# A change to a kernel

A Trainium2 kernel in raw Bass. Each change is traced through the code before it is run; then its result is given, and at the end why.

## The inputs

From the reference program:

~~~python
kernel_name = 'mk_pixart_seq_d2_seqx_r4_b3f794'
~~~

The reference program's inputs, by name, type and shape:

~~~text
x: float32 [2, 1024, 256]
cond_1024: float32 [2, 256]
ctx_1024: float32 [2, 154, 256]
L0_xcond_ln_gamma: float32 [256]
L0_xcond_ln_beta: float32 [256]
L0_xcond_Wq: float32 [256, 256]
L0_xcond_Wk: float32 [256, 256]
L0_xcond_Wv: float32 [256, 256]
L0_xcond_router_W: float32 [768, 3]
L0_xcond_router_b: float32 [3]
L0_xcond_e_w1: float32 [3, 768, 512]
L0_xcond_e_b1: float32 [3, 512]
L0_xcond_e_w2: float32 [3, 512, 256]
L0_xcond_e_b2: float32 [3, 256]
L0_xcond_gate_w1: float32 [768, 256]
L0_xcond_gate_b1: float32 [256]
L0_xcond_gate_w2: float32 [256, 256]
L0_xcond_gate_b2: float32 [256]
L0_xcond_out_w: float32 [256, 256]
L0_xcond_out_b: float32 [256]
L1_xcond_Wq: float32 [256, 256]
L1_xcond_bq: float32 [256]
L1_xcond_Wkv: float32 [256, 512]
L1_xcond_bkv: float32 [512]
L1_xcond_Wp: float32 [256, 256]
L1_xcond_bp: float32 [256]
L1_xcond_Wss_q: float32 [256, 512]
L1_xcond_bss_q: float32 [512]
L1_xcond_Wss_kv: float32 [256, 512]
L1_xcond_bss_kv: float32 [512]
~~~

## The kernel

This version passes the check below. Parts that the changes do not touch are left out, as marked.

~~~python
from contextlib import ExitStack
import concourse.bass as bass
from concourse import mybir
F32 = mybir.dt.float32
F32R = mybir.dt.float32r
ALU = mybir.AluOpType
ACT = mybir.ActivationFunctionType
AX = mybir.AxisListType
P = 128
BATCH, SEQ, D, CTX = 2, 1024, 256, 154
KC = D // P
TILE = 256
NSUB = TILE // P
TPB = SEQ // TILE
NT = BATCH * TPB
TAIL = CTX - P
EXPERTS, RH = 3, 512
ZCOLS = D + EXPERTS * RH
UCOLS = 256
NU = ZCOLS // UCOLS
HEADS, DH = 16, D // 16
PAIRS = HEADS // 2
GROUPS = HEADS // 4
STACK = 96
KROWS = STACK + 4
BROWS = STACK + 4
# ... lines 27 to 30 left out
ERING = 6
# ... lines 32 to 40 left out
C_ID, C_HEAD, C_ROW, C_PAIR, C_GROUP, C_SIGN, C_LOW, C_SEL = 0, 128, 130, 134, 136, 141, 142, 143
C_VEC = 151
BCOLS = 16
MROWS = STACK
# ... lines 45 to 47 left out
NCONST = C_RB + 4
def slot_heads():
    return [2 * (g + GROUPS * (i // 2)) + i % 2 for g in range(GROUPS) for i in range(4)]
def shape_constants(np):
# ... lines 52 to 58 left out
    c[STACK:KROWS, C_PAIR] = (1, 0, 1, 0)
    c[STACK:KROWS, C_PAIR + 1] = (0, 1, 0, 1)
# ... lines 61 to 63 left out
    c[STACK:BROWS, C_SIGN] = (-1, 1, 1, 1)
    for i in range(PAIRS):
        c[(i, 32 + i), C_SEL + i] = 1
    c[64:STACK, C_LOW] = 1
    c[STACK + 1, C_LOW] = 1
    return c
def packed(np, v):
# ... lines 71 to 82 left out
    contexts = np.zeros((BATCH, P, KC, 160), np.float32)
    tokens = np.zeros((P, BATCH, 2, D), np.float32)
    for b in range(BATCH):
# ... lines 86 to 108 left out
STEPS = {
# ... lines 110 to 137 left out
    "scalar": {
# ... lines 139 to 152 left out
        "att": ["e0", "e1"],
        "route": ["pm", "pd"],
        "logit": ["ex"],
        "z": ["t"],
        "h": ["h"],
        "gate": ["g"],
        "xhat": ["xh"],
        "qx": ["x0", "x1"],
        "query": ["q0", "q1"],
        "row": ["h"],
        "score": ["e"],
        "raw": ["v"],
# ... lines 165 to 171 stand in the diff
        "vt": ["l"],
        "w2": ["l"],
        "cb": ["cb"],
        "silu": ["sc"],
        "group": ["b"],
        "mod": ["mod"],
        "bq": ["bq"],
        "keyn": ["var"],
        "key": ["k", "kh", "kl", "v", "vt"],
        "ln": ["var"],
        "att": ["t"],
        "prob": ["r"],
# ... lines 184 to 201 left out
    "gpsimd": {
        "setup2": ["fill", "ones"],
# ... lines 204 to 214 left out
        "zero": ["h", "l0", "l1"],
# ... lines 216 to 283 left out
SETUP = {
# ... lines 285 to 290 left out
    "fill": (120.23, 120.27, 120.77, 120.82, 121.09, 121.76, 121.98, 127.05, 127.63, 128.86, 129.54, 129.71, 131.45, 131.47),
    "sel": 114.7, "unstack": 105, "bias2": (26.4, 26.7), "zero": 102.7,
# ... lines 293 to 295 left out
def schedule():
# ... lines 297 to 302 left out
    for name in ("setup", "load", "warm"):
# ... lines 304 to 321 left out
    for name in ("zero", "sel", "unstack"):
# ... lines 323 to 325 left out
    for i in range(FILLS):
        place(SETUP["fill"][i], ("fill", i))
    for t in range(NT):
# ... lines 329 to 349 left out
        for c in range(PAIRS):
# ... lines 351 to 375 left out
INSTANCE = {
# ... lines 377 to 381 left out
    "evac": lambda t, j: EXPERTS * t + j - 1, "most": lambda t, u: NSUB * PAIRS * t + u,
# ... lines 383 to 388 left out
def build(nc, a, out):
    with ExitStack() as ctx:
        def sem(name):
            return ctx.enter_context(nc.semaphore(name))
        def psum(name, shape):
            return ctx.enter_context(nc.psum_tensor(name, shape, F32))
        Z = psum("hidden_banks", [P, 2, 512])
        O = psum("token_bank", [P, 512])
        H = psum("head_bank", [P, 512])
        S = psum("score_banks", [P, MRING, 512])
# ... lines 399 to 402 left out
        def put(name, shape, dt=F32, offset=None):
            size = 4
            for n in shape[1:]:
                size *= n
            o = at[0] if offset is None else offset
            if offset is None:
                at[0] += (size + 31) // 32 * 32
            return nc.alloc_sbuf_tensor_at(name, shape, dt, offset=o)
# ... lines 411 to 417 left out
                start += (size + 31) // 32 * 32
            return made + [start]
        CN = put("constants", [P, NCONST])
        ident = CN[:, C_ID:C_ID + P]
        GAM, BET, BQ0, BK = (CN[:, C_VEC + i:C_VEC + i + KC] for i in (V_GAMMA, V_BETA, V_BQ, V_BK))
        CO = CN[:, C_VEC + V_COND:C_VEC + V_COND + BATCH * KC].rearrange("p (b k) -> p k b", k=KC)
        B2T = CN[:, C_VEC + V_B2:C_VEC + V_B2 + EXPERTS * KC].rearrange("p (e k) -> p k e", k=KC)
        BSS = CN[:, C_VEC + V_BSS:C_VEC + V_BSS + 8]
        RW = CN[:, C_RW:C_RW + 18].rearrange("p (k e) -> p k e", e=EXPERTS)
        RB = CN[:, C_RB:C_RB + EXPERTS]
        weights_at = at[0]
        WNh = put("hidden_w_high", [P, KC, ZCOLS], F32R)
# ... lines 430 to 436 stand in the diff
        GWh = put("gate_out_high", [P, KC, D], F32R)
        GWl = put("gate_out_low", [P, KC, D], F32R)
        WQh = put("query_w_high", [P, KC, D], F32R)
        WQl = put("query_w_low", [P, KC, D], F32R)
        WPh = put("proj_w_high", [P, GROUPS, D], F32R)
        WPl = put("proj_w_low", [P, GROUPS, D], F32R)
        A = put("score_w", [P, BATCH, KC, CTX + EXPERTS])
# ... lines 444 to 450 stand in the diff
        BSEL = put("bias_rows", [P, 2 + EXPERTS], F32R)
        columns_at = at[0]
        B2G = put("second_bias_columns", [P, KC, P])
        COT = put("condition_silu", [P, KC, BATCH])
        MOD = put("modulation", [P, 8, BATCH])
        BQ = put("query_bias", [P, KC, BATCH])
        HALF = put("minus_half", [P, NSUB])
        ST0 = put("stats0", [P, NSUB, 6])
        MV0 = put("mean_var0", [P, NSUB, 2])
        RS0 = put("rstd0", [P, NSUB])
        ST1 = put("stats1", [P, NSUB, 6])
        MV1 = put("mean_var1", [P, NSUB, 2])
        RS1 = put("rstd1", [P, NSUB])
        SF1 = put("shift1", [P, NSUB])
        TC = put("condition_tanh", [P, KC, BATCH])
# ... lines 466 to 480 left out
        LT = [put(f"tail_rows{b}", [P, KC, 32]) for b in range(BATCH)]
# ... lines 482 to 485 left out
        keys1_at = keys_at + 4 * PAIRS * 2 * CTX
# ... lines 487 to 490 left out
        assert used1 <= keys1_at + 4 * PAIRS * 2 * CTX
# ... lines 492 to 502 left out
        NXl = put("normed_low", [P, 2, KC, TILE], F32R)
        PTh = put("probs_T_high", [P, 2, TILE], F32R)
        PTl = put("probs_T_low", [P, 2, TILE], F32R)
        PTD = put("probs_T_tail", [P, 2, TILE], F32R)
        EB = put("exps", [P, NSUB, CTX], offset=at[0])
        xhat_at = at[0]
        XH0 = put("x_hat0", [P, NSUB, D])
        NXf = put("normed", [P, KC, TILE])
        PB = put("probs", [P, NSUB, P + STACK])
        GWR, CBF, CBH, _ = run(hidden_at, [("gate_out_raw", [P, KC, D], F32), ("second_bias_full", [P, D], F32),
                                           ("second_bias_high", [P, D], F32R)])
        BR, BRH, BRL, _ = run(high_at, [("hidden_bias", [ZCOLS // BCOLS, BCOLS], F32), ("hidden_bias_high", [ZCOLS // BCOLS, BCOLS], F32R),
                                        ("hidden_bias_low", [ZCOLS // BCOLS, BCOLS], F32R)])
# ... lines 516 to 522 stand in the diff
            ("sums_spread", [P, GROUPS, TILE], F32), ("outs_high", [P, GROUPS, TILE], F32R),
            ("outs_low", [P, GROUPS, TILE], F32R)])
        SDL, AHL, ALL, _ = run(weights_at, [
            ("last_sums_spread", [P, GROUPS, TILE], F32), ("last_outs_high", [P, GROUPS, TILE], F32R),
            ("last_outs_low", [P, GROUPS, TILE], F32R)])
        DUP = put("outs_twice", [P, GROUPS, TILE], offset=outs_at - 4 * GROUPS * TILE)
        DUPL = put("last_outs_twice", [P, GROUPS, TILE], offset=weights_at + 2 * 4 * GROUPS * TILE)
        SDN, AHN, ALN, spare = run(weights_at + 4 * KC * ZCOLS, [
            ("next_sums_spread", [P, GROUPS, TILE], F32), ("next_outs_high", [P, GROUPS, TILE], F32R),
            ("next_outs_low", [P, GROUPS, TILE], F32R)])
        DUPN = put("next_outs_twice", [P, GROUPS, TILE], offset=spare - 4 * GROUPS * TILE)
        SUMF = put("last_sums_first", [P, TILE], offset=spare)
        assert spare + 4 * TILE <= weights_at + 2 * 4 * KC * ZCOLS
        QSL, RAWL, spare = run(experts_at, [
            ("last_query_stack", [STACK, PAIRS, TILE], F32R), ("last_outs_and_sums", [P, GROUPS, TILE], F32)])
# ... lines 538 to 541 left out
        NMS, SELT, SELB, after = run(weights_at + 2 * 4 * KC * ZCOLS + 4 * ZCOLS, [
            ("max_halves", [MROWS, 2, TILE], F32R), ("head_rows_of_tails", [MROWS, PAIRS // 2, P], F32R), ("head_rows", [MROWS, PAIRS], F32R)])
        assert after <= weights_at + 2 * 4 * KC * ZCOLS + 2 * 4 * ZCOLS
# ... lines 545 to 547 left out
        XH2, KX, K1, after = run(R1, [("x_hat2", [P, 2, D], F32), ("ctx_mod_T", [P, KC, 224], F32),
                                      ("keys1", [P, KC, KCOLS], F32)])
        keep = R1 + 3 * 4 * KC * TILE
        assert after <= keep
        KMH, KML, VTM, after = run(keep, [("keys1_high", [P, KC, 2, CTX], F32R), ("keys1_low", [P, KC, 2, CTX], F32R),
                                          ("tail_values", [P, D], F32)])
        assert after <= exps_at
        WPR = put("proj_w_raw", [P, GROUPS, D], offset=exps_at)
        at[0] = max(end1, end2)
        setup_at = at[0]
        CXL = put("context_tokens", [P, BATCH, 2, D])
        QL = put("queries_low", [P, KC, TILE], F32R, offset=at[0])
        WQR = put("query_w_raw", [P, KC, D])
        XH1, NMH, NML, _ = run(setup_at, [("x_hat1", [P, NSUB, D], F32), ("max_high", [HEADS, TILE], F32R),
# ... lines 562 to 570 stand in the diff
            steps_of[id(made)] = STEPS[engine][stage]
            return made
        (tensor_cv, tensor_ck, tensor_fold, tensor_vw, tensor_vt, tensor_w2, tensor_cb, tensor_mod, tensor_bq,
         tensor_keyx, tensor_key, tensor_bias2, tensor_norm, tensor_att, tensor_prob, tensor_logit, tensor_z,
         tensor_p, tensor_qx, tensor_query, tensor_most, tensor_row, tensor_score, tensor_value, tensor_proj,
         tensor_last) = (
            step_sem("tensor", s) for s in STEPS["tensor"])
        (scalar_cv, scalar_ck, scalar_fold, scalar_gsplit, scalar_unit, scalar_vw, scalar_vt, scalar_w2,
         scalar_silu, scalar_split, scalar_keyx, scalar_bias2, scalar_norm, scalar_low, scalar_att,
         scalar_route, scalar_logit, scalar_z, scalar_h, scalar_gate, scalar_xhat, scalar_qx, scalar_query,
         scalar_row, scalar_score, scalar_raw, scalar_out) = (
            step_sem("scalar", s) for s in STEPS["scalar"])
        (vector_setup, vector_bias1, vector_fold, vector_vw, vector_vt, vector_w2, vector_cb, vector_silu,
# ... lines 584 to 591 left out
        vector_results = sem("vector_results")
        gpsimd_part = sem("gpsimd_part")
        small_loaded = sem("small_loaded")
        fold_loaded = [sem(f"fold{u}_loaded") for u in range(1, NU)]
        gate_w_loaded = sem("gate_w_loaded")
        first_loaded = [sem(f"first{i}_loaded") for i in range(3)]
        bias_placed = sem("bias_placed")
        x_loaded = [sem(f"x_slot{i}_loaded") for i in range(SLOTS)]
        unit_loaded = [sem(f"unit_ring{i}_loaded") for i in range(URING)]
        hidden_bias_loaded = sem("hidden_bias_loaded")
        out_w_loaded = sem("out_w_loaded")
        broadcasts_loaded = sem("broadcasts_loaded")
        modulation_w_loaded = sem("modulation_w_loaded")
        kv_w_loaded = sem("kv_w_loaded")
        context_tokens_loaded = sem("context_tokens_loaded")
        value_b_loaded = sem("value_b_loaded")
        query_w_loaded = sem("query_w_loaded")
        proj_low_made = sem("proj_low_made")
        proj_w_loaded = sem("proj_w_loaded")
        again_loaded = [sem(f"again_ring{i}_loaded") for i in range(2)]
        keys_placed = [sem(f"keys{b}_placed") for b in range(BATCH)]
# ... lines 613 to 618 stand in the diff
                return INSTANCE[key[0]](*key[1:])
            return key[1]
        def upto(semaphore, key, step):
            names = steps_of[id(semaphore)]
            return instance(key) * len(names) + names.index(step) + 1
        ring_of = ring_users()
        class Count:
            n = 0
            def one(self):
                self.n += 1
                return 1
        for e in STEPS:
# ... lines 631 to 644 left out
        def raw(ap):
            return ap.bitcast(F32)
        def row_source(t, h):
            if t < LAST:
                return NMH[:, :], NML[:, :], HEADS
            return NMS[0:PAIRS, h, :], NMS[32:32 + PAIRS, h, :], PAIRS
# ... lines 651 to 660 left out
        def stack_of(t):
            return QSL if t == LAST else QS
# ... lines 663 to 676 left out
        def _(sp):
            def unit_load(u):
                if u >= URING:
                    sp.wait_ge(tensor_vw, upto(tensor_vw, ("vw", 0, u - URING), "m"))
                    sp.wait_ge(tensor_vt, upto(tensor_vt, ("vt", u - URING), "m"))
                    sp.wait_ge(gpsimd_unit, upto(gpsimd_unit, ("unit", u - URING), "l"))
                sp.dma_start(U[:, u % URING, :, :], a["units"][u]).then_inc(unit_loaded[u % URING], 16)
            def fold_load(u):
                sp.dma_start(W2T[:, u - 1, :, :], a["folds"][:, u - 1, :, :]).then_inc(fold_loaded[u - 1], 16)
            def load(key):
                sp.dma_start(FW0[:, :], a["first"][:, 0, :]).then_inc(first_loaded[0], 16)
                sp.dma_start(FW1[:, :], a["first"][:, 1, :]).then_inc(first_loaded[1], 16)
                sp.dma_start(CN[:, :], a["small"]).then_inc(small_loaded, 16)
                sp.dma_start(X[:, 0, :, :], tokens_of(a["x"], 0)).then_inc(x_loaded[0], 16)
# ... lines 691 to 696 stand in the diff
                        row = STACK + 2 + i
                        sp.dma_start(raw(VWD[row:row + 1, b, :]), raw(part[:, :])).then_inc(bias_placed, 16)
                unit_load(2)
                sp.dma_start(OW[:, :, :], a["out_w"]).then_inc(out_w_loaded, 16)
                sp.dma_start(GWR[:, :, :], a["gate_out"]).then_inc(gate_w_loaded, 16)
                sp.dma_start(CBF[0:32, :], a["gate_rows"]).then_inc(broadcasts_loaded, 16)
                sp.dma_start(OB[:, :], a["out_b"].partition_broadcast(P)).then_inc(broadcasts_loaded, 16)
                unit_load(3)
                fold_load(1)
                unit_load(4)
                fold_load(2)
                sp.dma_start(X[:, 1, :, :], tokens_of(a["x"], 1)).then_inc(x_loaded[1], 16)
# ... lines 709 to 720 left out
                    for u in (4, 5, 6):
                        sp.wait_ge(tensor_vw, upto(tensor_vw, ("vw", 0, u), "m"))
                        sp.wait_ge(tensor_vt, upto(tensor_vt, ("vt", u), "m"))
                        sp.wait_ge(gpsimd_unit, upto(gpsimd_unit, ("unit", u), "l"))
                    sp.dma_start(WPR[:, :, :], a["proj_w"]).then_inc(proj_w_loaded, 16)
                    return
                sp.wait_ge(tensor_mod, upto(tensor_mod, ("mod", MODS - 1), "mod"))
                for t in range(2, SLOTS):
                    sp.dma_start(X[:, t, :, :], tokens_of(a["x"], t)).then_inc(x_loaded[t], 16)
            def pair_keys(key):
                b = key[1]
                sp.wait_ge(vector_key, upto(vector_key, key, "kl"))
# ... lines 733 to 740 stand in the diff
                                     raw(part[32 * r:32 * r + 32, :, :, :])).then_inc(keys_placed[b], 16)
            def stack(key):
                t, r = key[1:]
                sp.wait_ge(vector_query, upto(vector_query, ("query", t), "q1"))
                if t == LAST:
                    sp.wait_ge(tensor_p, upto(tensor_p, ("p", LAST, NU - 1), "p"))
                elif t:
                    sp.wait_ge(tensor_score, upto(tensor_score, ("score", t - 1, 3 * r + 2), "s"))
# ... lines 749 to 754 stand in the diff
            def row(key):
                t, h = key[1:]
                if t == LAST:
                    return
                sp.wait_ge(vector_row, upto(vector_row, key, "l"))
                high, low, rows = row_source(t, h)
                for j in range(2):
                    for i, part in enumerate((high, low)):
                        dst = STACK + 2 * i + j
                        sp.dma_start(raw(QS[dst:dst + 1, :, :]), raw(part[rows // 2 * j:rows // 2 * j + rows // 2, :])).then_inc(
                            maxima_placed, 16)
            def unstack(key):
                sp.wait_ge(gpsimd_zero, upto(gpsimd_zero, key, "l1"))
                for r in range(GROUPS):
                    rows = slice(32 * r, 32 * r + 32)
                    sp.dma_start(raw(LKH[rows, :, r, :]), raw(KS[1][0:32, 2 * r:2 * r + 2, :, :].rearrange("p f j n -> p f (j n)"))).then_inc(
                        last_keys_placed, 16)
                    for f in range(KC):
                        sp.dma_start(raw(LKL[f][rows, r, :]),
                                     raw(KS[1][64:STACK, 2 * r + f, :, :].rearrange("p j n -> p (j n)"))).then_inc(last_keys_placed, 16)
# ... lines 775 to 795 left out
            parts = {"load": load, "late": late, "stack": stack, "row": row, "proj": proj, "last": last, "reload": reload, "again": again, "key": pair_keys, "unstack": unstack}
# ... lines 797 to 800 left out
        def _(act):
            def setup(key):
# ... lines 803 to 806 left out
            def context_v(key):
                b = key[1]
                act.wait_ge(tensor_cv, upto(tensor_cv, key, "v"))
                act.wait_ge(vector_setup, upto(vector_setup, ("setup", 0), "fill"))
# ... lines 811 to 825 left out
                u = key[1]
                act.wait_ge(unit_loaded[u % URING], 16 * (u // URING + 1))
                nc.scalar.copy(WNh[:, :, unit_columns(u)], U[:, u % URING, 0:KC, :]).then_inc(scalar_unit, 1)
            def gate_split(key):
                act.wait_ge(gate_w_loaded, 16)
                nc.scalar.copy(GWh[:, :, :], GWR[:, :, :]).then_inc(scalar_gsplit, 1)
            def context_w(key):
                b, u = key[1:]
                act.wait_ge(tensor_vw, upto(tensor_vw, key, "m"))
                if b:
                    act.wait_ge(tensor_z, upto(tensor_z, ("z", AGAIN, u), "z"))
                nc.scalar.copy(VWh[:, unit_columns(u)], w_bank(b, u)).then_inc(scalar_vw, 1)
# ... lines 838 to 843 stand in the diff
                    nc.scalar.copy(VWD[0:32, b, unit_columns(u)], tail).then_inc(scalar_vt, 1)
                act.wait_ge(scalar_vt, upto(scalar_vt, key, "h1"))
                nc.scalar.copy(VWD[32:64, :, unit_columns(u)], raw(VWD[0:32, :, unit_columns(u)])).then_inc(scalar_vt, 1)
            def w2(key):
                u = key[1]
                act.wait_ge(tensor_w2, upto(tensor_w2, key, "m"))
                nc.scalar.mul(W2h[:, 2 * (u - 1):2 * u, :], halves(V0[:, :]), 0.25).then_inc(scalar_w2, 1)
            def split(key):
                high, full, loaded = ((WQh, WQR, query_w_loaded), (WPh, WPR, proj_w_loaded))[key[1]]
                act.wait_ge(loaded, 16)
                nc.scalar.copy(high[:, :, :], full[:, :, :]).then_inc(scalar_split, 1)
            def expert_bias(key):
                i = key[1]
                act.wait_ge(tensor_bias2, upto(tensor_bias2, key, "m"))
                if i:
                    nc.scalar.copy(BX3[:, :], V0[:, 0:D]).then_inc(scalar_bias2, 1)
                    return
                act.wait_ge(keys_placed[1], 16 * (3 * GROUPS + 1))
                act.wait_ge(vector_key, upto(vector_key, ("key", 1), "vt"))
                nc.scalar.copy(BX[:, :, :], halves(V0[:, :])).then_inc(scalar_bias2, 1)
            def keyx(key):
                b = key[1]
                act.wait_ge(tensor_keyx, upto(tensor_keyx, key, "t"))
                act.wait_ge(vector_mod, upto(vector_mod, ("mod", MODS - 1), "mod"))
                act.wait_ge(tensor_vt, upto(tensor_vt, ("vt", NU - 1), "m"))
                act.wait_ge(gpsimd_unit, upto(gpsimd_unit, ("unit", NU - 1), "l"))
                for m in range(KC):
                    nc.scalar.activation(KX[:, m, 0:CTX], S[:, 0, 160 * m:160 * m + CTX], ACT.Identity,
                                         scale=MOD[:, 4 + m, b:b + 1], bias=MOD[:, 6 + m, b:b + 1])
                    nc.scalar.activation(KX[:, m, CTX:CTX + TAIL], S[:, 0, 160 * m + P:160 * m + CTX], ACT.Identity,
                                         scale=MOD[:, 4 + m, b:b + 1], bias=MOD[:, 6 + m, b:b + 1]).then_inc(scalar_keyx, 1)
            def norm(key):
# ... lines 876 to 894 left out
            def route(key):
# ... lines 896 to 900 left out
                nc.scalar.copy(PTD[0:STACK, t % 2, :], H[0:STACK, TILE:2 * TILE]).then_inc(scalar_route, 1)
# ... lines 902 to 970 left out
            def score(key):
                t, w = key[1:]
                if w >= ERING:
                    act.wait_ge(tensor_value, upto(tensor_value, ("value", t, (w - ERING) // 3), "v"))
# ... lines 975 to 979 left out
                nc.scalar.activation(E[:, w % ERING, :], S[:, ring_of[key][0], :], ACT.Exp).then_inc(scalar_score, 1)
# ... lines 981 to 993 left out
            parts = {"setup": setup, "silu": silu, "cv": context_v, "ck": context_k, "fold": fold, "gsplit": gate_split, "unit": unit, "vw": context_w, "vt": context_tail,
# ... lines 995 to 1001 left out
        def _(dve):
# ... lines 1003 to 1006 left out
                    v.bn_stats(stats[0:rows, s, :], source(s)[0:rows, :]).then_inc(vector_results, results.one())
                dve.wait_ge(vector_results, results.n)
                for s, rows in chunks:
                    v.bn_aggr(mean_var[0:rows, s, :], stats[0:rows, s, :]).then_inc(vector_results, results.one())
                dve.wait_ge(vector_results, results.n)
                v.tensor_scalar(mean_var[:, :, 1], mean_var[:, :, 1], EPS, None, ALU.add).then_inc(own_sem, 1)
            tokens = [(s, P) for s in range(NSUB)]
            def split_low(dst, full, high):
                return v.tensor_tensor(dst, full, raw(high), ALU.subtract)
            def setup(key):
                v.memset(PB[:, :, :], 0.0).then_inc(vector_setup, 1)
                v.memset(HALF[:, :], -0.5)
# ... lines 1019 to 1024 stand in the diff
                dve.wait_ge(vector_results, results.n)
                split_low(BRL[:, :], BR[:, :], BRH[:, :]).then_inc(vector_bias1, 1)
            def silu(key):
                dve.wait_ge(scalar_silu, upto(scalar_silu, key, "tc"))
                v.scalar_tensor_tensor(out=COT[:, :, :], in0=TC[:, :, :], scalar=1.0, in1=CO[:, :, :],
                                       op0=ALU.add, op1=ALU.mult).then_inc(vector_silu, 1)
# ... lines 1031 to 1039 stand in the diff
                v.memset(B2G[:, :, 0:32], 0.0)
                v.tensor_copy(B2G[:, :, 32:P].rearrange("p k (e n) -> p k e n", e=EXPERTS),
                              B2T[:, :, :].unsqueeze(3).to_broadcast([P, KC, EXPERTS, 32])).then_inc(vector_group, 1)
            def mod(key):
                i = key[1]
                m = slice(2 * i, 2 * i + 2)
                dve.wait_ge(tensor_mod, upto(tensor_mod, key, "mod"))
                dve.wait_ge(vector_group, upto(vector_group, ("group", 0), "b"))
                v.scalar_tensor_tensor(out=MOD[:, m, :], in0=S[:, i % 2, 0:2 * BATCH].rearrange("p (m b) -> p m b", m=2),
                                       scalar=0.5, in1=BSS[:, m].unsqueeze(2).to_broadcast([P, 2, BATCH]),
                                       op0=ALU.mult, op1=ALU.add).then_inc(vector_mod, 1)
            def query_bias(key):
                dve.wait_ge(tensor_vt, upto(tensor_vt, ("vt", NU - 1), "m"))
# ... lines 1053 to 1055 left out
                v.tensor_tensor(BQ[:, :, :], S[:, 1, 0:KC * BATCH].rearrange("p (f b) -> p f b", f=KC),
                                BQ0[:, :].unsqueeze(2).to_broadcast([P, KC, BATCH]), ALU.add).then_inc(vector_bq, 1)
            def fold(key):
                b = key[1]
                if b == 0:
                    dve.wait_ge(small_loaded, 16)
                    dve.wait_ge(vector_setup, upto(vector_setup, ("setup", 0), "fill"))
# ... lines 1063 to 1065 left out
                v.tensor_copy(VRF[0:STACK, 1, 0:EXPERTS], S[0:STACK, 0, 4:4 + EXPERTS]).then_inc(vector_results, results.one())
# ... lines 1067 to 1070 left out
                split_low(VRC[64:STACK, b, 1, 0:4], VRF[64:STACK, 1, :], VRC[64:STACK, b, 1, 0:4]).then_inc(vector_fold, 1)
# ... lines 1072 to 1076 left out
            def context_tail(key):
                u = key[1]
                rows = slice(STACK, STACK + 2)
                for b in range(BATCH):
                    tail, anchor = tail_bank(u)[32 * b:32 * b + 32, 0:UCOLS], tail_bank(u)[64 + 32 * b:66 + 32 * b, 0:UCOLS]
                    dve.wait_ge(scalar_vt, upto(scalar_vt, key, f"h{b}"))
                    v.tensor_tensor(VWD[64:STACK, b, unit_columns(u)], tail, raw(VWD[0:32, b, unit_columns(u)]), ALU.subtract)
                    last = v.scalar_tensor_tensor(out=VWD[rows, b, unit_columns(u)], in0=anchor, scalar=CN[rows, C_LOW:C_LOW + 1],
                                                  in1=raw(VWD[rows, b, unit_columns(u)]), op0=ALU.mult, op1=ALU.subtract)
# ... lines 1086 to 1091 left out
            def bias_out(key):
# ... lines 1093 to 1100 left out
                v.scalar_tensor_tensor(out=CB[:, :], in0=raw(CBH[:, :]), scalar=CN[:, C_HEAD:C_HEAD + 1], in1=CBF[:, :],
# ... lines 1102 to 1110 left out
            def pair_keys(key):
# ... lines 1112 to 1120 left out
                else:
                    dve.wait_ge(keys_placed[0], 16 * (3 * GROUPS + 1))
# ... lines 1123 to 1129 left out
                for f in range(KC):
                    for j in range(2):
                        last = v.tensor_scalar(KMH[:, f, j, :], K1[:, f, P * j:P * j + CTX], CN[:, C_HEAD + j:C_HEAD + j + 1],
# ... lines 1133 to 1135 left out
                for f in range(KC):
                    for j in range(2):
                        last = v.scalar_tensor_tensor(out=KML[:, f, j, :], in0=K1[:, f, P * j:P * j + CTX],
                                                      scalar=CN[:, C_HEAD + j:C_HEAD + j + 1],
# ... lines 1140 to 1146 left out
                for i in range(2):
                    last = v.tensor_scalar(VT[b][:, i::2, 0:DH], VTM[:, :].rearrange("p (h r) -> p h r", r=DH)[:, i::2, :],
                                           CN[:, C_ROW + i:C_ROW + i + 1], None, ALU.mult)
# ... lines 1150 to 1154 left out
            def att(key):
# ... lines 1156 to 1162 left out
                v.tensor_tensor(LG[:, :, :], bank[:, :, CTX:CTX + EXPERTS],
                                RC[:, b, :].unsqueeze(1).to_broadcast([P, NSUB, EXPERTS]), ALU.add).then_inc(vector_att, 1)
# ... lines 1165 to 1168 left out
            def route(key):
# ... lines 1170 to 1172 left out
                split_low(PTD[32:64, t % 2, :], H[32:64, TILE:2 * TILE], PTD[32:64, t % 2, :]).then_inc(vector_route, 1)
# ... lines 1174 to 1260 left out
            def most(key):
# ... lines 1262 to 1264 left out
                first, step = (c, PAIRS) if t < LAST else (8 * (c // 4) + c % 4, 4)
# ... lines 1266 to 1295 left out
            def outs_low(key):
# ... lines 1297 to 1300 left out
                v.scalar_tensor_tensor(out=both[:, g, :], in0=raw(high[:, g, :]), scalar=CN[:, C_HEAD + 1:C_HEAD + 2], in1=twice[:, g, :],
# ... lines 1302 to 1311 left out
            parts = {"setup": setup, "bias1": hidden_bias, "silu": silu, "group": groups, "fold": fold,
                     "vw": context_w, "vt": context_tail, "w2": w2, "cb": bias_out, "mod": mod, "bq": query_bias, "keyn": keyn, "key": pair_keys, "ln": ln,
# ... lines 1314 to 1320 left out
        def _(pool):
# ... lines 1322 to 1324 left out
            def setup_values(key):
                p = nc.gpsimd
                p.memset(MV2[:, :, :], 1.0)
                for b in range(BATCH):
# ... lines 1329 to 1333 left out
                for b in range(BATCH):
                    for g in range(GROUPS):
                        p.memset(VA[b][:, 4 * g:4 * g + 4, DH + 4 * g:DH + 4 * g + 4], 1.0)
                        last = p.tensor_copy(VT[b][:, 4 * g:4 * g + 4, DH + 4 * g:DH + 4 * g + 4],
                                             CN[:, C_ROW:C_ROW + 4].unsqueeze(2).to_broadcast([P, 4, 4]))
# ... lines 1339 to 1375 left out
            def select(key):
# ... lines 1377 to 1379 left out
                p.tensor_copy(SELB[:, :], CN[0:MROWS, C_SEL:C_SEL + PAIRS])
                for j in range(2):
                    first = C_SEL + PAIRS // 2 * j
                    last = p.tensor_copy(SELT[:, :, 64 * j:64 * j + 64],
                                         CN[0:MROWS, first:first + PAIRS // 2].unsqueeze(2).to_broadcast([MROWS, PAIRS // 2, 64]))
# ... lines 1385 to 1408 left out
            def prob(key):
# ... lines 1410 to 1413 left out
                else:
                    pool.wait_ge(vector_setup, upto(vector_setup, ("setup", 0), "fill"))
                scale = SM0[:, 2, :].unsqueeze(2)
                nc.gpsimd.tensor_tensor(PB[:, :, 0:P], EB[:, :, 0:P], scale.to_broadcast([P, NSUB, P]), ALU.mult)
                nc.gpsimd.tensor_tensor(PB[:, :, P:P + STACK].rearrange("p s (j n) -> p s j n", j=3)[:, :, :, 0:TAIL],
                                        EB[:, :, P:CTX].unsqueeze(2).to_broadcast([P, NSUB, 3, TAIL]),
                                        scale.unsqueeze(3).to_broadcast([P, NSUB, 3, TAIL]), ALU.mult).then_inc(gpsimd_prob, 1)
            def split(key):
# ... lines 1422 to 1428 left out
                nc.gpsimd.tensor_scalar(low_[:, :, :], full[:, :, :], CN[:, C_HEAD:C_HEAD + 1], None, ALU.mult).then_inc(gpsimd_split, 1)
# ... lines 1430 to 1443 left out
            parts = {"setup2": setup_values, "gsplit": gate_split, "unit": unit, "split": split, "keyn": keyn, "ln": ln, "norm": norm, "prob": prob,
                     "low": low, "h": hidden, "qn": qn, "zero": zeros, "sel": select, "sum": sums}
# ... lines 1446 to 1449 left out
        def _(pe):
            mm = nc.tensor.matmul
            def exact(out_, left, right, start, stop, skip=False):
                (lh, ll), (rh, rl) = left, right
                mm(out_, lh, rh, start=start, stop=False, skip_group_check=skip)
                mm(out_, ll, rh, start=False, stop=False, skip_group_check=skip)
                return mm(out_, lh, rl, start=False, stop=stop, skip_group_check=skip)
            def plain(out_, pairs):
                for i, (l, r) in enumerate(pairs):
                    last = mm(out_, l, r, start=(i == 0), stop=(i == len(pairs) - 1))
# ... lines 1460 to 1465 left out
            def warm_up(key):
                pe.wait_ge(vector_setup, upto(vector_setup, ("setup", 0), "zero"))
                for _ in range(WARM):
                    mm(halves(Z[:, 1, :])[:, :, 0:P], PB[:, 0, 0:P], PB[:, :, 0:P], start=True, stop=True)
# ... lines 1470 to 1480 left out
            def fold(key):
# ... lines 1482 to 1496 left out
                plain(S[:, 0, 8:8 + EXPERTS], [(CO[:, k, b:b + 1].to_broadcast([P, P]), RW[:, 2 * KC + k, :])
# ... lines 1498 to 1514 left out
            def context_tail(key):
# ... lines 1516 to 1522 left out
                for k in range(KC):
                    for b in range(BATCH):
                        mm(tail_bank(u)[32 * b:32 * b + 32, 0:UCOLS], LT[b][:, k, :], U[:, u % URING, KC + k, :],
                           start=(k == 0), stop=(k == KC - 1))
                    for b in range(BATCH):
                        last = mm(tail_bank(u)[64 + 32 * b:96 + 32 * b, 0:UCOLS], CO[:, k, b:b + 1].to_broadcast([P, 32]),
# ... lines 1529 to 1547 left out
            def mod(key):
# ... lines 1549 to 1557 left out
                for j in range(2):
                    m = 2 * (i % 2) + j
                    last = plain(S[:, i % 2, BATCH * j:BATCH * j + BATCH],
                                 [(WSS[:, w, k, P * m:P * m + P], COT[:, k, :]) for k in range(KC)])
                last.then_inc(tensor_mod, 1)
            def query_bias(key):
# ... lines 1564 to 1566 left out
                for f in range(KC):
                    last = plain(S[:, 1, BATCH * f:BATCH * f + BATCH],
                                 [(WQR[:, k, P * f:P * f + P], MOD[:, 2 + k, :]) for k in range(KC)])
                last.then_inc(tensor_bq, 1)
            def keyx(key):
# ... lines 1572 to 1576 left out
                for k in range(KC):
                    pe.transpose(S[:, 0, 160 * k:160 * k + P], XH2[:, 0, P * k:P * k + P], ident)
                    last = pe.transpose(S[:, 0, 160 * k + P:160 * k + CTX], XH2[0:TAIL, 1, P * k:P * k + P],
                                        CN[0:TAIL, C_ID:C_ID + TAIL])
                last.then_inc(tensor_keyx, 1)
            def pair_keys(key):
# ... lines 1583 to 1596 left out
            def expert_bias(key):
# ... lines 1598 to 1602 left out
                for j in range(2 - i):
                    e = 1 + 2 * i + j
                    last = mm(V0[:, D * j:D * j + D], BSEL[:, e:e + 1].to_broadcast([P, P]), CB[:, :], start=True, stop=True)
# ... lines 1606 to 1628 left out
            def prob(key):
                t = key[1]
                pe.wait_ge(gpsimd_prob, upto(gpsimd_prob, key, "p"))
                for s in range(NSUB):
                    pe.transpose(H[:, P * s:P * s + P], PB[:, s, 0:P], ident)
                    last = pe.transpose(H[0:STACK, TILE + P * s:TILE + P * s + P], PB[:, s, P:P + STACK], ident)
                last.then_inc(tensor_prob, 1)
            def logit(key):
                t = key[1]
                b = t // TPB
                pe.wait_ge(vector_route, upto(vector_route, ("route", t), "dl"))
                for s in range(NSUB):
                    c = slice(P * s, P * s + P)
                    mm(H[:, 8 * s:8 * s + 8], PTh[:, t % 2, c], VRC[:, b, 0, :], start=(s == 0), stop=False, skip_group_check=True)
                    mm(H[:, 8 * s:8 * s + 4], PTl[:, t % 2, c], VRC[:, b, 0, 0:4], start=False, stop=False, skip_group_check=True)
                    last = mm(H[:, 8 * s:8 * s + 4], PTD[0:STACK, t % 2, c], VRC[0:STACK, b, 1, 0:4], start=False, stop=True,
                              skip_group_check=True)
                last.then_inc(tensor_logit, 1)
            def hidden_half(t, u, i):
                c = slice(UCOLS * u + P * i, UCOLS * u + P * i + P)
                half = Z[:, hidden_bank(t, u), TILE * i:TILE * i + TILE]
                for m in range(KC):
# ... lines 1651 to 1657 stand in the diff
                if u == 0:
                    pe.wait_ge(gpsimd_low, upto(gpsimd_low, ("low", t), "n"))
                    pe.wait_ge(vector_route, upto(vector_route, ("route", t), "dl"))
                if t == 0:
                    pe.wait_ge(gpsimd_unit, upto(gpsimd_unit, ("unit", u), "l"))
                    pe.wait_ge(vector_vw, upto(vector_vw, ("vw", 0, u), "l"))
                    pe.wait_ge(vector_vt, upto(vector_vt, ("vt", u), "l"))
                    if u == 0:
                        pe.wait_ge(vector_group, upto(vector_group, ("group", 0), "b"))
                        pe.wait_ge(bias_placed, 16 * 2 * BATCH)
                elif t == AGAIN + 1:
                    pe.wait_ge(vector_vw, upto(vector_vw, ("vw", 1, u), "l"))
# ... lines 1670 to 1677 left out
            def second(key):
# ... lines 1679 to 1695 left out
                for i in range(2):
                    wh, wl = (GWh[:, i, :], GWl[:, i, :]) if u == 0 else (W2h[:, 2 * (u - 1) + i, :], W2l[:, 2 * (u - 1) + i, :])
                    for s in range(NSUB):
# ... lines 1699 to 1702 left out
                        if u % 2 == 0 and i == 1 and (t < PLAIN or u == 0):
                            last = mm(bank, BSEL[:, j:j + 1].to_broadcast([P, P]), CB[:, :], start=False, stop=True, skip_group_check=True)
# ... lines 1705 to 1742 left out
            def most(key):
# ... lines 1744 to 1752 left out
                if u == 0 and t % TPB == 0:
                    pe.wait_ge(keys_placed[b], 16 * (3 * GROUPS + 1))
# ... lines 1755 to 1761 left out
                else:
                    mm(bank, QS[0:STACK, c, P * s:P * s + P],
                       KS[b][0:STACK, c, :, :].rearrange("p j n -> p (j n)"), start=True, stop=True).then_inc(tensor_most, 1)
            def row(key):
                t, h = key[1:]
                rows = row_source(t, h)[2]
                pe.wait_ge(vector_most, upto(vector_most, ("most", t, NSUB * PAIRS * (h + 1) // parts_of(t) - 1), "s"))
                ring_free(key)
                for s in range(NSUB):
                    last = pe.transpose(S[0:rows, ring_of[key][0], P * s:P * s + P], MX[:, s, rows * h:rows * h + rows], ident)
                last.then_inc(tensor_row, 1)
            def score(key):
                t, w = key[1:]
                b = t // TPB
                g, i = divmod(w, 3)
                if t == LAST:
                    if w % (SCORES // 2) == 0:
                        pe.wait_ge(vector_row, upto(vector_row, ("row", LAST, w // (SCORES // 2)), "l"))
                    if i == 0:
# ... lines 1781 to 1786 stand in the diff
                    k0 = (P * j + 2 * TAIL * j) if i < 2 else LAST_TAIL
                    left = KS[b][:, c, :, :].rearrange("p j n -> p (j n)")[:, k0:k0 + P]
                    bank = S[:, ring_of[key][0], TILE * j:TILE * j + TILE]
                    if t < LAST:
                        last = mm(bank, left, QS[:, c, :], start=True, stop=True)
                        continue
                    mm(bank, left[0:STACK, :], QSL[:, c, :], start=True, stop=False)
                    k = c % 4 + 4 * j
                    maxima = SELB[:, k:k + 1].to_broadcast([MROWS, P]) if i < 2 else SELT[:, c % 4, :]
                    last = mm(bank, maxima, NMS[:, g // 2, :], start=False, stop=True)
                last.then_inc(tensor_score, 1)
            def value(key):
# ... lines 1799 to 1811 left out
                for i in range(4):
                    mm(V0[32 * i:32 * i + 32, TILE * (g % 2):TILE * (g % 2) + TILE], VA[b][:, 4 * g + i, :],
                       E[:, (w + i // 2) % ERING, TILE * (i % 2):TILE * (i % 2) + TILE], start=True, stop=False)
                for i in range(4):
                    last = mm(V0[32 * i:32 * i + 32, TILE * (g % 2):TILE * (g % 2) + TILE], VT[b][:, 4 * g + i, :],
                              E[:, (w + 2) % ERING, TILE * (i // 2):TILE * (i // 2) + TILE], start=False, stop=True)
                last.then_inc(tensor_value, 1)
            def proj_part(t, s, groups):
                both = out_tiles(t)[2]
                c = slice(P * s, P * s + P)
                for g in groups:
                    mm(proj_bank(t, s), both[:, g, c], WPh[:, g, :], start=(g == 0), stop=False)
                    last = mm(proj_bank(t, s), both[:, g, c], WPl[:, g, :], start=False, stop=(g == GROUPS - 1))
                    if g == 0:
                        mm(proj_bank(t, s), BSEL[:, 1 + EXPERTS:2 + EXPERTS].to_broadcast([P, P]), CB[:, :], start=False, stop=False)
# ... lines 1827 to 1848 left out
            def fill(key):
                if key[1] == 0:
                    pe.wait_ge(vector_evac, upto(vector_evac, ("evac", LAST, EXPERTS), "o"))
                for _ in range(4):
                    mm(O[:, 0:TILE], WPh[:, 0, 0:P], WPh[:, 0, :], start=True, stop=True)
            parts = {"warm": warm_up, "fill": fill, "cv": context_v, "ck": context_k, "fold": fold, "vw": context_w, "vt": context_tail, "w2": w2, "cb": bias_out, "mod": mod, "bq": query_bias,
                     "keyx": keyx, "key": pair_keys, "bias2": expert_bias, "norm": norm, "att": att, "prob": prob, "logit": logit,
# ... lines 1856 to 1860 left out
def kernel(**inputs):
# ... lines 1862 to 1869 left out
    out = nc.dram_tensor("out", (BATCH, SEQ, D), F32, kind="ExternalOutput").ap()
# ... lines 1871 to 1873 left out
~~~

## The check

Each version is built for the chip and then run in the instruction-level simulator with its race detector on. The run must end, and the outputs must be finite and agree with the reference within bounds. A version can fail by a data race, a semaphore race, a deadlock, NaN or inf, wrong values, a read of memory that it has not written, or a refusal by the build. The simulator fills memory that was never written with NaN and refuses most reads of bytes that still belong to an earlier tile. The race detector takes semaphore waits and drains, with what follows from them, as order. Queue order serves between TensorE's matmuls and transposes, except in the row-tile case below; on another engine it does not order a compute instruction's write after an earlier compute instruction's read, whatever the distance. It also counts as data races, when nothing orders them, two engines on one PSUM bank and 32-partition quadrant, reads included; two matmuls from different row tiles of one tiling mode into one bank and quadrant; and two Pool instructions in which different Q7 cores both read or both write the same 16 partitions, the cores being counted from each operand's start partition. A wait on an engine's compute instruction covers its earlier compute instructions. Most reads of SBUF or PSUM bytes last written under another tensor's name are refused, padding included.

## Change 1, to the kernel above

~~~diff
--- before.py
+++ after.py
@@ -165,7 +165,7 @@
         "out": ["h"],
     },
     "vector": {
-        "setup": ["zero", "fill"],
+        "setup": ["zero", "fill", "pad"],
         "bias1": ["b"],
         "fold": ["VR", "RC"],
         "vw": ["l"],
@@ -430,7 +430,7 @@
         WNl = put("hidden_w_low", [P, KC, ZCOLS], F32R)
         VWh = put("context_w_high", [P, ZCOLS], F32R)
         VWl = put("context_w_low", [P, ZCOLS], F32R)
-        VWD = put("context_w_tail", [BROWS, BATCH, ZCOLS], F32R)
+        VWD = put("context_w_tail", [P, BATCH, ZCOLS], F32R)
         experts_at = at[0]
         W2h = put("expert_out_high", [P, 2 * (NU - 1), D], F32R)
         W2l = put("expert_out_low", [P, 2 * (NU - 1), D], F32R)
@@ -444,7 +444,7 @@
         VRC = put("router_context", [P, BATCH, 2, 8], F32R)
         RC = put("router_const", [P, BATCH, EXPERTS])
         keys_at = at[0]
-        KS = [put(f"pair_keys{b}", [KROWS, PAIRS, 2, CTX], F32R) for b in range(BATCH)]
+        KS = [put(f"pair_keys{b}", [P, PAIRS, 2, CTX], F32R) for b in range(BATCH)]
         VA = [put(f"head_values{b}", [P, HEADS, 2 * DH]) for b in range(BATCH)]
         VT = [put(f"head_values_tail{b}", [P, HEADS, 2 * DH]) for b in range(BATCH)]
         CB = put("second_bias", [P, D], F32R)
@@ -516,7 +516,7 @@
         R1 = at[0]
         QH, XQh, XQl, QS, E, RAW, SUM, end1 = run(R1, [
             ("queries_high", [P, KC, TILE], F32R), ("query_in_high", [P, KC, TILE], F32R), ("query_in_low", [P, KC, TILE], F32R),
-            ("query_stack", [KROWS, PAIRS, TILE], F32R), ("exp_ring", [P, ERING, 512], F32),
+            ("query_stack", [P, PAIRS, TILE], F32R), ("exp_ring", [P, ERING, 512], F32),
             ("outs_and_sums", [P, GROUPS, TILE], F32), ("sums", [P, TILE], F32)])
         exps_at = R1 + 3 * 4 * KC * TILE + 4 * PAIRS * TILE
         SD, AH, AL, outs_at = run(exps_at, [
@@ -562,9 +562,10 @@
                                           ("max_low", [HEADS, TILE], F32R)])
         bias_at = at[0]
         BV = put("value_bias_row", [P, D])
-        PP = put("pair_rows", [KROWS, 2, CTX], F32R)
+        PP = put("pair_rows", [P, 2, CTX], F32R)
         BX = put("expert_bias", [P, 2, D], offset=bias_at)
         BX3 = put("expert_bias3", [P, D], offset=columns_at)
+        PP_ZEROS = PP[KROWS:P, :, :].rearrange("p j n -> p (j n)")[:, 0:TILE]
         steps_of = {}
         def step_sem(engine, stage):
             made = sem(f"{engine}_{stage}")
@@ -613,6 +614,7 @@
         pair_placed = [sem(f"query_pairs{r}_placed") for r in range(GROUPS)]
         maxima_placed = sem("maxima_placed")
         last_keys_placed = sem("last_keys_placed")
+        queries_padded = sem("queries_padded")
         stored = sem("stored")
         def instance(key):
             if key[0] in INSTANCE:
@@ -691,6 +693,7 @@
                 sp.dma_start(SCW2[:, :, :], a["query_score_w"]).then_inc(first_loaded[2], 16)
                 unit_load(0)
                 unit_load(1)
+                sp.wait_ge(vector_setup, upto(vector_setup, ("setup", 0), "pad"))
                 sp.wait_ge(vector_bias1, upto(vector_bias1, ("bias1", 0), "b"))
                 for i, part in enumerate((BRH, BRL)):
                     for b in range(BATCH):
@@ -733,8 +736,8 @@
                 sp.wait_ge(vector_group, upto(vector_group, ("group", 0), "b"))
                 if b:
                     sp.wait_ge(tensor_w2, upto(tensor_w2, ("w2", NU - 1), "m"))
-                sp.dma_start(raw(KS[b][STACK:KROWS, :, :, :]),
-                             raw(PP[STACK:KROWS, :, :]).unsqueeze(1).to_broadcast([KROWS - STACK, PAIRS, 2, CTX])).then_inc(keys_placed[b], 16)
+                sp.dma_start(raw(KS[b][STACK:P, :, :, :]),
+                             raw(PP[STACK:P, :, :]).unsqueeze(1).to_broadcast([P - STACK, PAIRS, 2, CTX])).then_inc(keys_placed[b], 16)
                 for r in range(GROUPS):
                     for j, part in enumerate((KMH, KMH, KML)):
                         sp.dma_start(raw(KS[b][32 * j:32 * j + 32, 2 * r:2 * r + 2, :, :]),
@@ -749,6 +752,9 @@
                 else:
                     sp.wait_ge(keys_placed[1], 16 * (3 * GROUPS + 1))
                     sp.wait_ge(vector_key, upto(vector_key, ("key", 1), "vt"))
+                if t == 0 and r == 0:
+                    sp.dma_start(raw(QS[KROWS:P, :, :]), raw(PP_ZEROS).unsqueeze(1).to_broadcast([P - KROWS, PAIRS, TILE])).then_inc(
+                        queries_padded, 16)
                 for j, part in enumerate((QH, QL, QH)):
                     sp.dma_start(raw(stack_of(t)[32 * j:32 * j + 32, 2 * r:2 * r + 2, :]),
                                  raw(part[32 * r:32 * r + 32, :, :])).then_inc(pair_placed[r], 16)
@@ -838,6 +844,8 @@
             def context_tail(key):
                 u = key[1]
                 act.wait_ge(tensor_vt, upto(tensor_vt, key, "m"))
+                if u == 0:
+                    act.wait_ge(vector_setup, upto(vector_setup, ("setup", 0), "pad"))
                 for b in range(BATCH):
                     tail, anchor = tail_bank(u)[32 * b:32 * b + 32, 0:UCOLS], tail_bank(u)[64 + 32 * b:66 + 32 * b, 0:UCOLS]
                     nc.scalar.copy(VWD[STACK:STACK + 2, b, unit_columns(u)], anchor)
@@ -1019,6 +1027,7 @@
                 for b in range(BATCH):
                     v.memset(LT[b][:, :, :], 0.0)
                 v.memset(VRF[:, :, :], 0.0).then_inc(vector_setup, 1)
+                v.memset(raw(VWD[STACK:P, :, :]), 0.0).then_inc(vector_setup, 1)
             def hidden_bias(key):
                 dve.wait_ge(hidden_bias_loaded, 16)
                 v.tensor_copy(BRH[:, :], BR[:, :]).then_inc(vector_results, results.one())
@@ -1031,9 +1040,9 @@
             def groups(key):
                 dve.wait_ge(small_loaded, 16)
                 dve.wait_ge(vector_setup, upto(vector_setup, ("setup", 0), "fill"))
-                v.tensor_copy(PTD[STACK:BROWS, :, :], CN[STACK:BROWS, C_SIGN:C_SIGN + 1].unsqueeze(2).to_broadcast([BROWS - STACK, 2, TILE]))
+                v.tensor_copy(PTD[STACK:P, :, :], CN[STACK:P, C_SIGN:C_SIGN + 1].unsqueeze(2).to_broadcast([P - STACK, 2, TILE]))
                 for j in range(2):
-                    v.tensor_copy(PP[STACK:KROWS, j, :], CN[STACK:KROWS, C_PAIR + j:C_PAIR + j + 1].to_broadcast([KROWS - STACK, CTX]))
+                    v.tensor_copy(PP[STACK:P, j, :], CN[STACK:P, C_PAIR + j:C_PAIR + j + 1].to_broadcast([P - STACK, CTX]))
                 scales = BSS[:, :].rearrange("p (w i m) -> p w i m", w=2, i=2)[:, :, 0, :]
                 v.tensor_scalar(scales, scales, 1.0, None, ALU.add)
                 v.tensor_copy(BSEL[:, :], CN[:, C_GROUP:C_GROUP + 2 + EXPERTS])
@@ -1651,7 +1660,7 @@
                     exact(half, (WNh[:, m, c], WNl[:, m, c]), (NXh[:, t % 2, m, :], NXl[:, t % 2, m, :]), m == 0, False)
                 b = t // TPB
                 exact(half, (VWh[:, c], VWl[:, c]), (PTh[:, t % 2, :], PTl[:, t % 2, :]), False, False)
-                return mm(half, VWD[0:BROWS, b, c], PTD[0:BROWS, t % 2, :], start=False, stop=True)
+                return mm(half, VWD[:, b, c], PTD[:, t % 2, :], start=False, stop=True)
             def hidden_first(key):
                 t, u = key[1:]
                 g = NU * t + u
@@ -1781,6 +1790,8 @@
                         pe.wait_ge(pair_placed[g], 16 * 3 * (t + 1))
                 elif w == 0:
                     pe.wait_ge(maxima_placed, 16 * 4 * (t + 1))
+                    if t == 0:
+                        pe.wait_ge(queries_padded, 16)
                 ring_free(key)
                 for j in range(2):
                     c = 2 * g + (i if i < 2 else j)
~~~

### Trace

1. The diff, hunk by hunk.
- Vector `setup` gains a third step, "pad".
- `VWD`, `KS[b]`, `QS` and `PP` grow from 100 partitions to 128. Free sizes stay the same.
- `PP_ZEROS` is a view of `PP[100:128]`, first 256 of 308 elements. `queries_padded` is a new semaphore.
- SP load waits for "pad" before the bias rows. The `KS` DMA covers rows 96:128. A new DMA at `t == 0 and r == 0` fills `QS[100:128]` from `PP_ZEROS`.
- ScalarE `context_tail` waits for "pad" at u = 0. VectorE memsets `VWD[96:128]`. `groups` widens its writes of `PTD` and `PP`.
- TensorE takes all 128 rows of `VWD` and `PTD` for hidden, and waits for `queries_padded` at the first score.

2. Space. `put` multiplies `shape[1:]` only, so the partition counts change no offset: `VWD` is 2*1792*4 = 14336 bytes before and after, and `QS` is 8*256*4 = 8192. No sum moves. The view `PP_ZEROS` takes 256 of 2*154 = 308 elements, which is in bounds.

3. `VWD` padding. Does the memset erase rows written by others? It writes partitions 96..127. ScalarE writes rows 96 and 97 from `VWD[STACK:STACK + 2, ...]`, now after "pad" at u = 0; later u follow on the same queue. SP places rows 98 and 99 after its own "pad" wait. The VectorE tail update of rows 96:98 follows `scalar_vt`. Rows 100..127 keep zero in both batches. TensorE waits for `vector_vt` and `bias_placed`; both follow from "pad". The memset starts at partition 96, spans 32 partitions and writes fp32 SBUF through `raw`. This closes.

4. Step names. `upto` for "fill" is 0*3 + 1 + 1 = 2, and for "pad" it is 3. The setup code increments once more after the old last increment, so "pad" is reached and waits for "fill" keep their value. The pad memset waits for nothing, so no cycle starts there.

5. `PTD`. `groups` writes 96:128 from `CN[.., C_SIGN]`; the printed assignment sets rows 96..99 only. The fill of the constants array is partly left out; zero elsewhere fits the code. Later writes to `PTD` cover `[0:STACK]`, so rows 96..127 survive for both t % 2 halves. TensorE waits for `vector_group` at t = 0, u = 0. The contribution is zero times zero.

6. `KS`. `PP[96:128, j, :]` comes from `C_PAIR + j`, with rows 96..99 set. SP waits for `vector_group` "b" before broadcasting to 32 partitions, 8 pairs. The DMA still adds one 16, so 16*(3*4 + 1) = 208 stands. For b = 1 the same `tensor_w2` wait covers the added rows. `score` reads 128 rows of `KS` and `QS` for t < LAST, and `most` and the last tile use only 0:96.

7. Destination of the new DMA. `QS` begins at R1 + 6144, the same address as `keep`, so it covers `KMH`, `KML` and `VTM` (2464 + 2464 + 1024 = 5952 bytes). Could the pad overwrite live data there? SP has waited for `keys_placed[1]` at 208, which covers the DMAs that read `KMH` and `KML`, and for `vector_key` "vt", which covers the read of `VTM`. The destination is free. The other stack DMAs write rows 0..95 and the maxima rows 96..99, so they are disjoint from 100..127. `queries_padded` reaches 16 once and TensorE waits for 16 at t = 0, w = 0.

8. Source of the new DMA. Who owns the bytes of `PP_ZEROS` when it runs? The layout is `bias_at = at[0]`, then `BV = put("value_bias_row", [P, D])`, 1024 bytes, then `PP` at bias_at + 1024, 1232 bytes. Next, `BX = put("expert_bias", [P, 2, D], offset=bias_at)` is 2*256*4 = 2048 bytes, so it spans bias_at .. bias_at + 2048. Its second half is exactly the first 1024 bytes of `PP`, which is exactly the 256 floats of `PP_ZEROS`, and `BX` covers all 128 partitions.

9. When is `BX` written? ScalarE `expert_bias` at i = 0 waits for `tensor_bias2`, then `keys_placed[1]` at 208 and `vector_key` ("key", 1) "vt", then runs `nc.scalar.copy(BX[:, :, :], halves(V0[:, :]))`. In the passing code that wait ended the life of `PP`: its last reader was the first of the 13 DMAs of batch 1. The changed code reads `PP` again in `stack(0, 0)`, which waits for the same two conditions plus `vector_query` ("query", 0) "q1". ScalarE waits for nothing that the new DMA increments; `queries_padded` is awaited only by TensorE before scores. So the read is never ordered ahead of the `BX` write.

10. Is the write ordered ahead of the read? The queue orders are partly left out. `bias2` is placed at 26.4 and 26.7, after the batch 1 keys, which need the last `w2`. The query of tile 0 needs that same `w2` through `second`, then evacuation, normalisation, `qx` and the query matmul, so it probably comes later. ScalarE has a `query` stage with q0 and q1, and the low part that VectorE makes presumably depends on the high part. With `bias2` earlier on the ScalarE queue, the `BX` copy is complete before `vector_query` reaches q1. The DMA then reads bytes last written as `expert_bias` under the name `pair_rows`.

11. Would the values rescue it? `BX` holds biases in rows 100..127, so `QS` would get those, and `KS` rows 100..127 are zero. The scores would be unaffected. That removes a numerical fault but not the refused read.

12. Weighing. The `VWD`, `PTD`, `KS` and `QS` destination edits close. The fault is the late read of `PP_ZEROS` after `BX` takes its bytes. If the ScalarE queue puts `bias2` before the tile 0 query, as the times suggest, it is a read of another tensor's data. If the order were reversed, the same pair would be an unordered DMA read and ScalarE write. The forecast is the refused read, with a data race as the runner-up.

Verdict before the run: it reads memory that it has not written, or goes out of bounds (chance of passing: 4 in 100).

### Result

The version failed with a data race.

~~~text
RaceCondition: Single-core race (core 0)
WRITE(expert_bias_176) without proper synchronization with prior op READ(pair_rows_175) that updates None to 16, but this WRITE only waited on None >= 0. The prior op is SDMA packets on HWDGE queue of SP (qSPDynamicHW) engines 0,1,2,3,4,5,6,7,8,9,10,11,12,13 (#63 on engine 0).
Prior Instruction I-276 :  SP DMACopy wait:S[vector_key]>=10 out=[dt.float32@query_stack_133_set+204800:[[2048, 28], [256, 8], [1, 256]]] in=[dt.float32@pair_rows_175_set+30800:[[308, 28], [0, 8], [1, 256]]] queue=qSPDynamicHW mode=Copy oob_is_err=True cce_op=AluOpType.bypass single_packet=False ant_dge_precooked=False  update:S[queries_padded]+=16
Current Instruction I-772 : ACT TensorCopy wait:S[vector_key]>=10 out=[dt.float32@expert_bias_176_set:[[512, 128], [1, 512]]] in=[dt.float32@value_bank_set:[[512, 128], [1, 512]]]  update:S[scalar_bias2]++1
~~~

## Trying a fix

Step 9 found it: the queries_padded DMA reads pair_rows_175 at element 30800 = 100*308, inside the 512 floats per partition of expert_bias_176. Both sides wait for vector_key>=10, neither for the other. The repair keeps the zeros outside `BX`: floats 256 onward of each `PP` row lie past its end.

~~~diff
--- before.py
+++ after.py
@@ -566,5 +566,5 @@
         BX = put("expert_bias", [P, 2, D], offset=bias_at)
         BX3 = put("expert_bias3", [P, D], offset=columns_at)
-        PP_ZEROS = PP[KROWS:P, :, :].rearrange("p j n -> p (j n)")[:, 0:TILE]
+        PP_ZEROS = PP[KROWS:P, :, :].rearrange("p j n -> p (j n)")[:, TILE:TILE + 32]
         steps_of = {}
         def step_sem(engine, stage):
@@ -754,5 +754,6 @@
                     sp.wait_ge(vector_key, upto(vector_key, ("key", 1), "vt"))
                 if t == 0 and r == 0:
-                    sp.dma_start(raw(QS[KROWS:P, :, :]), raw(PP_ZEROS).unsqueeze(1).to_broadcast([P - KROWS, PAIRS, TILE])).then_inc(
+                    sp.dma_start(raw(QS[KROWS:P, :, :].rearrange("p f n -> p (f n)").rearrange("p (m n) -> p m n", n=32)),
+                                 raw(PP_ZEROS).unsqueeze(1).to_broadcast([P - KROWS, PAIRS * TILE // 32, 32])).then_inc(
                         queries_padded, 16)
                 for j, part in enumerate((QH, QL, QH)):
~~~

`BX` ends at bias_at + 2048, and the new source spans bias_at + 2048 to 2176, inside the 1232 bytes of `PP`, which end at 2256. The two no longer share a byte, so either order serves and no wait is added that could deadlock. The destination still gets 64*32 = 2048 floats per partition and one increment of 16. The risks are an alias of the widened rows in a left-out line and the new view; both look small. Chance of passing: 82 in 100.

The patched version passed the check.

The run confirms that the moved source removes the race; the patched version was not run on a chip. The patch cures the fault: reader and writer touch different bytes, no wait is added and no part of the change is given up. The call that widened rows meet no alias in left-out lines was a guess, and the check reported none.

## Why change 1 failed

The rule comes from the code and the message: a write over bytes that a DMA reads needs an order behind that DMA, and a condition that both sides wait for gives none. Before the change the `keys_placed[1]` wait was enough, because `PP` had no later reader.

The race exists on a chip too, but likely without numerical harm (not run). A late read puts finite biases in `QS` rows 100 to 127. `score` multiplies them by `KS` rows that appear to be zero, with part of the constants not printed, and `most` and the last tile stop at `STACK`.

The trace in hindsight. Steps 8 and 9 found the pair and the missing order, but step 10 chose the wrong side of it. It took `"bias2": (26.4, 26.7)` to precede the tile 0 query on the ScalarE queue, and the forecast was a refused read.

That time was never set against the others printed: `"unstack": 105`, `"zero": 102.7` and fills from 120.23, near the end of eight tiles. On that scale 26.4 likely falls after the first query, so the read comes first.

The message agrees: it gives the read of `pair_rows` as the prior op and the write of `expert_bias` as the current one. The pass of the patched version does not bear on this order, since its two accesses share no byte.

Step 12 ranked the race second, though step 9 had already shown that nothing made ScalarE await the new DMA. The byte counts in steps 2, 7 and 8 hold.

To carry over. When a change adds a later DMA read of a buffer whose bytes another tensor reuses, check that the reusing write is ordered behind that DMA, or that the read keeps to bytes the other tensor leaves alone. Before calling it a stale read, compare the printed schedule times to see which side likely comes first; the times only suggest this, and they order nothing between the two.
